# A change to a kernel

A Trainium2 kernel in raw Bass. Each change is traced through the code before it is run; then its result is given, and at the end why.

## The inputs

The reference program's inputs, by name, type and shape:

~~~text
dense_ctx: float32 [512, 16]
ids: int32 [512, 39]
tbl_0: float32 [125000, 16]
tbl_1: float32 [125000, 16]
tbl_2: float32 [125000, 16]
tbl_3: float32 [12500, 16]
tbl_4: float32 [12500, 16]
tbl_5: float32 [12500, 16]
tbl_6: float32 [125000, 16]
tbl_7: float32 [12500, 16]
tbl_8: float32 [125000, 16]
tbl_9: float32 [12500, 16]
tbl_10: float32 [1250, 16]
tbl_11: float32 [12500, 16]
tbl_12: float32 [125000, 16]
tbl_13: float32 [1000, 16]
tbl_14: float32 [12500, 16]
tbl_15: float32 [125000, 16]
tbl_16: float32 [12500, 16]
tbl_17: float32 [125000, 16]
tbl_18: float32 [125000, 16]
tbl_19: float32 [125000, 16]
tbl_20: float32 [125000, 16]
tbl_21: float32 [125000, 16]
tbl_22: float32 [125000, 16]
tbl_23: float32 [125000, 16]
tbl_24: float32 [1250, 16]
tbl_25: float32 [1000, 16]
tbl_26: float32 [1250, 16]
tbl_27: float32 [1000, 16]
tbl_28: float32 [1000, 16]
tbl_29: float32 [12500, 16]
tbl_30: float32 [12500, 16]
tbl_31: float32 [1000, 16]
tbl_32: float32 [1000, 16]
tbl_33: float32 [1000, 16]
tbl_34: float32 [1250, 16]
tbl_35: float32 [1000, 16]
tbl_36: float32 [1000, 16]
tbl_37: float32 [1000, 16]
tbl_38: float32 [12500, 16]
W_top1: float32 [400, 512]
b_top1: float32 [512]
W_top2: float32 [512, 256]
b_top2: float32 [256]
W_top3: float32 [256, 1]
L0_rec_W0: float32 [128, 1521]
L0_rec_b0: float32 [128]
L0_rec_W1: float32 [128, 4992]
L0_rec_b1: float32 [128]
L0_rec_W2: float32 [128, 4992]
L0_rec_b2: float32 [128]
~~~

## The kernel

This version passes the check below.

~~~python
from contextlib import ExitStack
import concourse.bass as bass
from concourse import mybir
B, F, D, H = 512, 39, 16, 128
P = 128
COLS = 512
TILES_PER_GROUP = COLS // P
GROUPS = B * D // COLS
TILES = GROUPS * TILES_PER_GROUP
GB = COLS // D
TB = P // D
QUARTERS = B // P
FD = F * D
J1 = F + 1
SHIFTS = F // 2 + 1
PER_BLOCK = P // F
BLOCKS = -(-SHIFTS // PER_BLOCK)
ROWS = [F * min(PER_BLOCK, SHIFTS - PER_BLOCK * b) for b in range(BLOCKS)]
PAIRS = PER_BLOCK * F
STACK = 2 * F
UNITS = COLS // H
CHUNKS = -(-F // UNITS)
WIDTH = [min(UNITS, F - UNITS * c) for c in range(CHUNKS)]
T_BANKS = 5
ACT_CHUNKS = [0, 1, 3, 5, 7, 9]
DVE_CHUNKS = [c for c in range(CHUNKS) if c not in ACT_CHUNKS]
NA, ND = len(ACT_CHUNKS), len(DVE_CHUNKS)
RED = 4
HR = H // RED
X0_COPIES = 3
W2_SLOT = 3
W2_LOADS = -(-F // W2_SLOT)
W2_SLOTS = 3
SMALL_LOADS = 8
TOP_LOADS = 6
PIECES = [(0, 3), (3, 4)]
FOLD = 8
TOP1, TOP2 = 512, 256
M1, M2 = TOP1 // P, TOP2 // P
SEL_AT = [5 + 4 * b for b in range(BLOCKS)]
PAIR_AT = [p + 4 for p in SEL_AT]
AHEAD = 15
GATHERS = (3, 2, 2, 3)
STORE_AT = 10
G_AT = 5
G_COPY_AT = 7
BIAS_AT = 5
X1_LO_AT = 37
Z0_AT = 39
SUM_AT = (1, 3, 5, 7)
def tower_program(nc, ids, tables, dense_t, pair_a, pair_b, w1, w2, b0, b1, b2,
                  top1, top_b1, top2, top_b2, top3, select, consts, out):
    f32, f32r, i32 = mybir.dt.float32, mybir.dt.float32r, mybir.dt.int32
    ALU = mybir.AluOpType
    ACT = mybir.ActivationFunctionType
    AX = mybir.AxisListType
    ctx = ExitStack()
    with ctx:
        def sb(name, shape, dt=f32):
            return ctx.enter_context(nc.sbuf_tensor(name, shape, dt))
        def pb(name, shape):
            return ctx.enter_context(nc.psum_tensor(name, shape, f32))
        def sem(name):
            return ctx.enter_context(nc.semaphore(name))
        idx = sb("idx", [P, QUARTERS * F], i32)
        emb = sb("emb", [P, 2, FD])
        emb_dram = nc.dram_tensor("emb_scratch", (B, FD), f32, kind="Internal").ap()
        rep = sb("rep", [PAIRS, COLS])
        stack = sb("stack", [STACK, COLS], f32r)
        x0t = sb("x0t", [P, TILES_PER_GROUP, J1])
        diag = sb("diag", [P, 2, TB, J1])
        pairs = sb("pairs", [PAIRS, 2, COLS])
        x1 = sb("x1", [P, COLS])
        x1_hi = sb("x1_hi", [P, COLS], f32r)
        x1_lo = sb("x1_lo", [P, COLS], f32r)
        prod = sb("prod", [P, 2, J1, H])
        x2 = sb("x2", [P, 2, H])
        G = sb("G", [P, J1, B])
        w1_hi = sb("w1_hi", [P, F * H], f32r)
        w1_lo = sb("w1_lo", [P, F * H], f32r)
        w2_ring = sb("w2_ring", [P, W2_SLOTS, W2_SLOT * H])
        w_pair = sb("w_pair", [PAIRS, BLOCKS * H])
        sel = sb("sel", [STACK, BLOCKS * PAIRS + J1], f32r)
        mask_low = sb("mask_low", [P, TB + 1])
        mask = mask_low[:, 0:TB]
        low_rows = mask_low[0:STACK, TB:TB + 1]
        z0 = sb("z0", [P, B])
        bias = sb("bias", [P, 2 + M1 + M2])
        bias16 = sb("bias16", [P, 1])
        w3 = sb("w3", [P, M2])
        flat_g = G[:, :, :].rearrange("p j b -> p (j b)")
        w1_raw = flat_g[:, 0:F * H]
        at = F * H
        pair_a_raw = flat_g[0:PAIRS, at:at + BLOCKS * H]
        at += BLOCKS * H
        pair_b_raw = flat_g[0:PAIRS, at:at + BLOCKS * H]
        at += BLOCKS * H
        sel_raw = flat_g[0:STACK, at:at + BLOCKS * PAIRS + J1]
        flat_p = prod[:, :, :, :].rearrange("p a j h -> p (a j h)")
        wt1 = flat_p[:, 0:4 * TOP1].rearrange("p (c n) -> p c n", c=4)
        wt2 = flat_p[:, 4 * TOP1:4 * TOP1 + M1 * TOP2].rearrange("p (c n) -> p c n", c=M1)
        at = 4 * TOP1 + M1 * TOP2
        h1 = flat_p[:, at:at + M1 * B].rearrange("p (c n) -> p c n", c=M1)
        at += M1 * B
        h2 = flat_p[:, at:at + M2 * B].rearrange("p (c n) -> p c n", c=M2)
        at += M2 * B
        z2 = flat_p[:, at:at + B]
        dense = flat_p[0:D, at + B:at + 2 * B]
        y = flat_p[0:1, at + 2 * B:at + 3 * B]
        t_bank = [pb(f"t_bank{i}", [P, COLS]) for i in range(T_BANKS)]
        sel_bank = pb("sel_bank", [P, COLS])
        x1_bank = pb("x1_bank", [P, COLS])
        small_bank = pb("small_bank", [P, COLS])
        g_psum = small_bank[:, 0:TB * J1].rearrange("p (b j) -> p b j", b=TB)
        x0t_psum = t_bank[(CHUNKS - 1) % T_BANKS][:, WIDTH[-1] * H:WIDTH[-1] * H + J1]
        ids_loaded = sem("ids_loaded")
        w_loaded = sem("w_loaded")
        small_loaded = sem("small_loaded")
        ones_set = sem("ones_set")
        bias16_ready = sem("bias16_ready")
        gathered = [sem(f"gathered{q}") for q in range(QUARTERS)]
        emb_stored = [sem(f"emb_stored{q}") for q in range(QUARTERS)]
        w_split_hi = sem("w_split_hi")
        w_split_lo = sem("w_split_lo")
        sel_ready = sem("sel_ready")
        w_pair_ready = sem("w_pair_ready")
        x0_loaded = sem("x0_loaded")
        stack_hi = sem("stack_hi")
        stack_lo = sem("stack_lo")
        x0t_mm = sem("x0t_mm")
        x0t_ready = sem("x0t_ready")
        sel_mm = sem("sel_mm")
        pair_ready = sem("pair_ready")
        pair_mm = sem("pair_mm")
        x1_ready = sem("x1_ready")
        x1_hi_ready = sem("x1_hi_ready")
        x1_lo_ready = sem("x1_lo_ready")
        z0_ready = sem("z0_ready")
        t_mm = sem("t_mm")
        act_scaled = sem("act_scaled")
        dve_scaled = sem("dve_scaled")
        summed = sem("summed")
        folded = sem("folded")
        diag_ready = sem("diag_ready")
        g_mm = sem("g_mm")
        g_copied = sem("g_copied")
        w2_loaded = [sem(f"w2_loaded{i}") for i in range(W2_SLOTS)]
        w2_used = sem("w2_used")
        z2_ready = sem("z2_ready")
        top_loaded = sem("top_loaded")
        top_mm = sem("top_mm")
        h_ready = sem("h_ready")
        y_ready = sem("y_ready")
        y_stored = sem("y_stored")
        block = ctx.enter_context(nc.Block())
        def scaled_before(t, c):
            tile, chunk = (t, c - T_BANKS) if c >= T_BANKS else (t - 1, c - T_BANKS + CHUNKS)
            if chunk in ACT_CHUNKS:
                return act_scaled, tile * NA + (ACT_CHUNKS.index(chunk) + 1)
            return dve_scaled, tile * ND + (DVE_CHUNKS.index(chunk) + 1)
        @block.sync
        def _(sp):
            sp.dma_start(idx[:, :].rearrange("p (q f) -> p q f", q=QUARTERS),
                         ids.rearrange("(q p) f -> p q f", p=P)).then_inc(ids_loaded, 16)
            sp.dma_start(sel_raw, select).then_inc(w_loaded, 16)
            sp.dma_start(pair_a_raw, pair_a).then_inc(w_loaded, 16)
            sp.dma_start(pair_b_raw, pair_b).then_inc(w_loaded, 16)
            sp.dma_start(w1_raw, w1).then_inc(w_loaded, 16)
            for slot in range(2):
                sp.dma_start(prod[:, slot, F, :], b1.to_broadcast([P, H])).then_inc(small_loaded, 16)
            sp.dma_start(mask_low[:, :], consts).then_inc(small_loaded, 16)
            sp.dma_start(bias[:, 0:1], b0).then_inc(small_loaded, 16)
            sp.dma_start(bias[:, 1:2], b2).then_inc(small_loaded, 16)
            sp.dma_start(bias[:, 2:2 + M1], top_b1).then_inc(small_loaded, 16)
            sp.dma_start(bias[:, 2 + M1:], top_b2).then_inc(small_loaded, 16)
            sp.dma_start(w3[:, :], top3).then_inc(small_loaded, 16)
            for i in range(W2_SLOTS):
                sp.dma_start(w2_ring[:, i, :], w2[:, i * W2_SLOT * H:(i + 1) * W2_SLOT * H]).then_inc(w2_loaded[i], 16)
            def load_x0(g):
                src = emb_dram[bass.ds(g * GB, GB), :].rearrange("b (f d) -> f b d", d=D)
                for row in range(0, PAIRS, F):
                    sp.dma_start(rep[row:row + F, :].rearrange("f (b d) -> f b d", d=D), src).then_inc(x0_loaded, 16)
            for q in range(QUARTERS):
                sp.wait_ge(emb_stored[q], 16)
                if q == 0:
                    load_x0(0)
                with sp.Fori(max(q * GROUPS // QUARTERS, 1), (q + 1) * GROUPS // QUARTERS) as g:
                    sp.wait_ge(pair_ready, g * BLOCKS)
                    sp.wait_ge(stack_lo, g)
                    load_x0(g)
            sp.wait_ge(summed, TILES * RED)
            for c in range(3):
                sp.dma_start(wt1[:, c, :], top1[c * P:(c + 1) * P, :]).then_inc(top_loaded, 16)
            sp.dma_start(wt1[0:D, 3, :], top1[3 * P:3 * P + D, :]).then_inc(top_loaded, 16)
            sp.dma_start(dense, dense_t).then_inc(top_loaded, 16)
            sp.dma_start(wt2, top2.rearrange("(c p) n -> p c n", p=P)).then_inc(top_loaded, 16)
            for i in range(W2_SLOTS, W2_LOADS):
                n = min(W2_SLOT, F - i * W2_SLOT)
                sp.wait_ge(w2_used, i - W2_SLOTS + 1)
                sp.dma_start(w2_ring[:, i % W2_SLOTS, 0:n * H],
                             w2[:, i * W2_SLOT * H:(i * W2_SLOT + n) * H]).then_inc(w2_loaded[i % W2_SLOTS], 16)
            sp.wait_ge(y_ready, 1)
            sp.dma_start(out.rearrange("b o -> o b"), y).then_inc(y_stored, 16)
            sp.wait_ge(y_stored, 16)
        @block.gpsimd
        def _(pool):
            pool.memset(x0t[:, :, :], 1.0).then_inc(ones_set, 1)
            pool.wait_ge(ids_loaded, 16)
            def gather(q, f):
                if q >= 2 and f == 0:
                    pool.wait_ge(emb_stored[q - 2], 16)
                pool.indirect_dma_start(
                    out=emb[:, q % 2, f * D:(f + 1) * D], out_offset=None, in_=tables[f],
                    in_offset=bass.IndirectOffsetOnAxis(ap=idx[:, q * F + f:q * F + f + 1], axis=0),
                ).then_inc(gathered[q], 16)
            def store(q):
                pool.wait_ge(gathered[q], 16 * F)
                pool.dma_start(emb_dram[q * P:(q + 1) * P, :], emb[:, q % 2, :]).then_inc(emb_stored[q], 16)
            def diagonal(t, slot, first):
                pool.wait_ge(x0t_ready, t + 1)
                if not first:
                    pool.wait_ge(g_mm, t - 1)
                pool.tensor_tensor(
                    diag[:, slot % 2, :, :],
                    x0t[:, slot:slot + 1, :].to_broadcast([P, TB, J1]),
                    mask.unsqueeze(2).to_broadcast([P, TB, J1]), ALU.mult).then_inc(diag_ready, 1)
            def fold(t, slot):
                ends = 2 * FOLD // UNITS
                pool.wait_ge(act_scaled, t * NA + sum(c < ends for c in ACT_CHUNKS))
                pool.wait_ge(dve_scaled, t * ND + sum(c < ends for c in DVE_CHUNKS))
                pool.tensor_tensor(prod[:, slot % 2, FOLD:2 * FOLD, :], prod[:, slot % 2, FOLD:2 * FOLD, :],
                                   prod[:, slot % 2, 0:FOLD, :], ALU.add).then_inc(folded, 1)
            for f in range(F):
                gather(0, f)
            store(0)
            pool.wait_ge(small_loaded, 16 * SMALL_LOADS)
            left = [(q, f) for q in range(1, QUARTERS) for f in range(F)]
            def gather_some(n):
                for q, f in left[:n]:
                    gather(q, f)
                del left[:n]
            gather_some(AHEAD)
            def group(g, first=False, gathers=False):
                for s in range(TILES_PER_GROUP):
                    t = g * TILES_PER_GROUP + s
                    fold(t, s)
                    diagonal(t, s, first and s < 2)
                    if gathers:
                        gather_some(GATHERS[s])
                        if t % (TILES // QUARTERS) == STORE_AT:
                            store(1 + t // (TILES // QUARTERS))
            for g in range(GROUPS - GROUPS // QUARTERS):
                group(g, first=g == 0, gathers=True)
            with pool.Fori(GROUPS - GROUPS // QUARTERS, GROUPS) as g:
                group(g)
        @block.tensor
        def _(pe):
            def select_pairs(g, b):
                if b == 0:
                    pe.wait_ge(stack_lo, g + 1)
                if not (b == 0 and isinstance(g, int) and g == 0):
                    pe.wait_ge(pair_ready, g * BLOCKS + b)
                pe.matmul(sel_bank[0:ROWS[b], :], sel[:, b * PAIRS:b * PAIRS + ROWS[b]], stack[:, :],
                          start=True, stop=True).then_inc(sel_mm, 1)
            def pair_product(g, b):
                pe.wait_ge(pair_ready, g * BLOCKS + (b + 1))
                if b == 0 and not (isinstance(g, int) and g == 0):
                    pe.wait_ge(x1_ready, g)
                pe.matmul(x1_bank[:, :], w_pair[0:ROWS[b], b * H:(b + 1) * H], pairs[0:ROWS[b], b % 2, :],
                          start=b == 0, stop=b == BLOCKS - 1).then_inc(pair_mm, 1)
            def transpose_x0(s):
                pe.matmul(x0t_psum, stack[:, s * P:(s + 1) * P], sel[:, BLOCKS * PAIRS:],
                          start=True, stop=True).then_inc(x0t_mm, 1)
            def g_product(t, slot):
                pe.wait_ge(summed, (t + 1) * RED)
                pe.wait_ge(diag_ready, t + 1)
                if not (isinstance(t, int) and t == 0):
                    pe.wait_ge(g_copied, t)
                pe.matmul(small_bank[:, 0:TB * J1], x2[:, slot % 2, :],
                          diag[:, slot % 2, :, :].rearrange("p b j -> p (b j)"),
                          start=True, stop=True).then_inc(g_mm, 1)
            def t_chunk(t, s, c, first_tile, last):
                if not (first_tile and c < T_BANKS):
                    pe.wait_ge(*scaled_before(t, c))
                if c == CHUNKS - 1 - T_BANKS:
                    pe.wait_ge(x0t_ready, TILES if last else t + TILES_PER_GROUP)
                if c == CHUNKS - 1 and not last:
                    transpose_x0(s)
                cols = slice(c * COLS, c * COLS + WIDTH[c] * H)
                acc = t_bank[c % T_BANKS][:, 0:WIDTH[c] * H]
                hi, lo = x1_hi[:, s * P:(s + 1) * P], x1_lo[:, s * P:(s + 1) * P]
                pe.matmul(acc, hi, w1_hi[:, cols], start=True, stop=False)
                pe.matmul(acc, hi, w1_lo[:, cols], start=False, stop=False)
                pe.matmul(acc, lo, w1_hi[:, cols], start=False, stop=True).then_inc(t_mm, 1)
            def group(g, first=False, last=False):
                for s in range(TILES_PER_GROUP):
                    t = g * TILES_PER_GROUP + s
                    pe.wait_ge(x1_lo_ready, g * len(PIECES) + (1 if s < 3 else 2))
                    for c in range(CHUNKS):
                        p = s * CHUNKS + c
                        t_chunk(t, s, c, first and s == 0, last)
                        if c == G_AT and not (first and s < 2):
                            g_product(t - 2, s)
                        if not last:
                            if p in SEL_AT:
                                select_pairs(g + 1, SEL_AT.index(p))
                            if p in PAIR_AT:
                                pair_product(g + 1, PAIR_AT.index(p))
            pe.wait_ge(sel_ready, 1)
            pe.wait_ge(w_pair_ready, 1)
            for b in range(BLOCKS):
                select_pairs(0, b)
                if b < TILES_PER_GROUP:
                    if b > 0:
                        pe.wait_ge(x0t_ready, b)
                    transpose_x0(b)
                if b > 0:
                    pair_product(0, b - 1)
            pair_product(0, BLOCKS - 1)
            pe.wait_ge(w_split_lo, 1)
            group(0, first=True)
            with pe.Fori(1, GROUPS - 1) as g:
                group(g)
            group(GROUPS - 1, last=True)
            g_product(TILES - 2, 0)
            g_product(TILES - 1, 1)
            pe.wait_ge(g_copied, TILES)
            for j in range(F):
                i, k = j // W2_SLOT, j % W2_SLOT
                if k == 0:
                    pe.wait_ge(w2_loaded[i % W2_SLOTS], 16 * (i // W2_SLOTS + 1))
                mm = pe.matmul(t_bank[0][:, :], w2_ring[:, i % W2_SLOTS, k * H:(k + 1) * H], G[:, j, :],
                               start=j == 0, stop=j == F - 1)
                if k == W2_SLOT - 1 or j == F - 1:
                    mm.then_inc(w2_used, 1)
            pe.wait_ge(top_loaded, 16 * TOP_LOADS)
            pe.wait_ge(z0_ready, GROUPS)
            feats = [z0[:, :], G[:, F, :], dense, z2]
            weights = [(0, P), (1, P), (3, D), (2, P)]
            for m in range(M1):
                for n in range(3):
                    w, k = weights[n]
                    pe.matmul(t_bank[1 + m][:, :], wt1[0:k, w, m * P:(m + 1) * P], feats[n],
                              start=n == 0, stop=False)
            pe.wait_ge(z2_ready, 1)
            for m in range(M1):
                pe.matmul(t_bank[1 + m][:, :], wt1[:, 2, m * P:(m + 1) * P], feats[3],
                          start=False, stop=True).then_inc(top_mm, 1)
            for m in range(M2):
                for c in range(M1):
                    pe.wait_ge(h_ready, c + 1)
                    mm = pe.matmul((sel_bank, x1_bank)[m][:, :], wt2[:, c, m * P:(m + 1) * P], h1[:, c, :],
                                   start=c == 0, stop=c == M1 - 1)
                mm.then_inc(top_mm, 1)
            for m in range(M2):
                pe.wait_ge(h_ready, M1 + m + 1)
                mm = pe.matmul(small_bank[0:1, :], w3[:, m:m + 1], h2[:, m, :], start=m == 0, stop=m == M2 - 1)
            mm.then_inc(top_mm, 1)
        @block.scalar
        def _(act):
            def copy_x0t(g, s, first):
                t = g * TILES_PER_GROUP + s
                act.wait_ge(x0t_mm, t + 1)
                if not first:
                    prev = t - TILES_PER_GROUP
                    act.wait_ge(act_scaled, (prev + 1) * NA)
                    act.wait_ge(dve_scaled, (prev + 1) * ND)
                    act.wait_ge(diag_ready, prev + 1)
                act.activation(x0t[:, s, 0:F], x0t_psum[:, 0:F], ACT.Copy).then_inc(x0t_ready, 1)
            def split_x0_hi(g, first):
                act.wait_ge(x0_loaded, (g + 1) * (16 * X0_COPIES))
                if not first:
                    act.wait_ge(x0t_mm, g * TILES_PER_GROUP)
                    act.wait_ge(sel_mm, g * BLOCKS)
                act.activation(stack[:, :], rep[0:STACK, :], ACT.Copy).then_inc(stack_hi, 1)
            def bias_x1(g, first):
                act.wait_ge(pair_mm, (g + 1) * BLOCKS)
                if not first:
                    act.wait_ge(x1_lo_ready, g * len(PIECES))
                    act.wait_ge(z0_ready, g)
                act.activation(x1[:, :], x1_bank[:, :], ACT.Identity, bias=bias[:, 0:1]).then_inc(x1_ready, 1)
            def split_x1_hi(g, i, first):
                a, b = PIECES[i]
                act.wait_ge(x1_ready, g + 1)
                if not first:
                    act.wait_ge(t_mm, (g - 1) * (TILES_PER_GROUP * CHUNKS) + b * CHUNKS)
                act.activation(x1_hi[:, a * P:b * P], x1[:, a * P:b * P], ACT.Copy).then_inc(x1_hi_ready, 1)
            def copy_g(t, g, s):
                act.wait_ge(g_mm, t + 1)
                act.activation(G[:, :, bass.ds(g * GB + s * TB, TB)].rearrange("p j b -> p b j"),
                               g_psum, ACT.Copy).then_inc(g_copied, 1)
            def scale_chunk(t, s, c, first):
                act.wait_ge(t_mm, t * CHUNKS + (c + 1))
                if c == ACT_CHUNKS[0]:
                    act.wait_ge(x0t_ready, t + 1)
                    if not (first and s < 2):
                        act.wait_ge(summed, (t - 1) * RED)
                for u in range(WIDTH[c]):
                    j = c * UNITS + u
                    last = act.activation(prod[:, s % 2, j, :], t_bank[c % T_BANKS][:, u * H:(u + 1) * H],
                                          ACT.Copy, scale=x0t[:, s, j:j + 1])
                last.then_inc(act_scaled, 1)
            def group(g, first=False, last=False):
                for s in range(TILES_PER_GROUP):
                    t = g * TILES_PER_GROUP + s
                    for c in ACT_CHUNKS:
                        scale_chunk(t, s, c, first)
                        if s == 0 and c == 1:
                            split_x1_hi(g, 1, first)
                        if c == 0:
                            if s > 0 and not last:
                                copy_x0t(g + 1, s - 1, False)
                            if s == 0 and not first:
                                copy_x0t(g, TILES_PER_GROUP - 1, False)
                        if c == G_COPY_AT and not (first and s < 2):
                            copy_g(t - 2, g if s >= 2 else g - 1, (s - 2) % TILES_PER_GROUP)
                        if not last:
                            if s == 0 and c == 1:
                                split_x0_hi(g + 1, False)
                            if s == 3 and c == BIAS_AT:
                                bias_x1(g + 1, False)
                                split_x1_hi(g + 1, 0, False)
            act.wait_ge(w_loaded, 16 * 4)
            act.activation(sel[:, :], sel_raw, ACT.Copy).then_inc(sel_ready, 1)
            act.activation(w1_hi[:, :], w1_raw, ACT.Copy).then_inc(w_split_hi, 1)
            act.wait_ge(ones_set, 1)
            act.wait_ge(small_loaded, 16 * SMALL_LOADS)
            split_x0_hi(0, True)
            for s in range(TILES_PER_GROUP):
                copy_x0t(0, s, True)
            bias_x1(0, True)
            split_x1_hi(0, 0, True)
            group(0, first=True)
            with act.Fori(1, GROUPS - 1) as g:
                group(g)
            group(GROUPS - 1, last=True)
            copy_g(TILES - 2, GROUPS - 1, 2)
            copy_g(TILES - 1, GROUPS - 1, 3)
            act.wait_ge(bias16_ready, 1)
            act.wait_ge(w2_used, W2_LOADS)
            act.activation(z2, t_bank[0][:, :], ACT.Identity, bias=bias16[:, 0:1]).then_inc(z2_ready, 1)
            for m in range(M1):
                act.wait_ge(top_mm, m + 1)
                act.activation(h1[:, m, :], t_bank[1 + m][:, :], ACT.Relu, bias=bias[:, 2 + m:3 + m]).then_inc(h_ready, 1)
            for m in range(M2):
                act.wait_ge(top_mm, M1 + m + 1)
                act.activation(h2[:, m, :], (sel_bank, x1_bank)[m][:, :], ACT.Relu,
                               bias=bias[:, 2 + M1 + m:3 + M1 + m]).then_inc(h_ready, 1)
            act.wait_ge(top_mm, M1 + M2 + 1)
            act.activation(y, small_bank[0:1, :], ACT.Copy).then_inc(y_ready, 1)
        @block.vector
        def _(dve):
            def split_x0_lo(g):
                dve.wait_ge(stack_hi, g + 1)
                dve.scalar_tensor_tensor(out=stack[:, :], in0=rep[0:STACK, :], scalar=low_rows, in1=stack[:, :],
                                         op0=ALU.mult, op1=ALU.subtract).then_inc(stack_lo, 1)
            def form_pairs(g, b, first):
                dve.wait_ge(sel_mm, g * BLOCKS + (b + 1))
                if not (first and b < 2):
                    dve.wait_ge(pair_mm, g * BLOCKS + max(b - 1, 0))
                dve.tensor_tensor(pairs[0:ROWS[b], b % 2, :], sel_bank[0:ROWS[b], :], rep[0:ROWS[b], :],
                                  ALU.mult).then_inc(pair_ready, 1)
            def split_x1_lo(g, i):
                a, b = PIECES[i]
                dve.wait_ge(x1_hi_ready, g * len(PIECES) + (i + 1))
                dve.tensor_tensor(x1_lo[:, a * P:b * P], x1[:, a * P:b * P], x1_hi[:, a * P:b * P],
                                  ALU.subtract).then_inc(x1_lo_ready, 1)
            def sum_z0(g):
                dve.wait_ge(x1_ready, g + 1)
                dve.tensor_reduce(z0[:, bass.ds(g * GB, GB)],
                                  x1[:, :].rearrange("p (b d) -> p b d", d=D), AX.X, ALU.add)\
                   .then_inc(z0_ready, 1)
            def scale_chunk(t, s, c, first):
                dve.wait_ge(t_mm, t * CHUNKS + (c + 1))
                if c == DVE_CHUNKS[0]:
                    dve.wait_ge(x0t_ready, t + 1)
                    if not (first and s < 2):
                        dve.wait_ge(summed, (t - 1) * RED)
                j, n = c * UNITS, WIDTH[c]
                dve.tensor_tensor(prod[:, s % 2, j:j + n, :],
                                  t_bank[c % T_BANKS][:, 0:n * H].rearrange("p (j h) -> p j h", h=H),
                                  x0t[:, s, j:j + n].unsqueeze(2).to_broadcast([P, n, H]),
                                  ALU.mult).then_inc(dve_scaled, 1)
            def sum_over_j(t, slot, i, first):
                if i == 0:
                    dve.wait_ge(act_scaled, (t + 1) * NA)
                    dve.wait_ge(dve_scaled, (t + 1) * ND)
                    dve.wait_ge(folded, t + 1)
                    if not first:
                        dve.wait_ge(g_mm, t - 1)
                h = slice(i * HR, (i + 1) * HR)
                dve.tensor_reduce(x2[:, slot % 2, h], prod[:, slot % 2, FOLD:, h].rearrange("p j h -> p h j"),
                                  AX.X, ALU.add).then_inc(summed, 1)
            def group(g, first=False, last=False):
                for s in range(TILES_PER_GROUP):
                    t = g * TILES_PER_GROUP + s
                    for c in range(CHUNKS):
                        p = s * CHUNKS + c
                        if c in DVE_CHUNKS:
                            scale_chunk(t, s, c, first)
                        if not last:
                            if p in SEL_AT:
                                form_pairs(g + 1, SEL_AT.index(p), False)
                            if p == 2:
                                split_x0_lo(g + 1)
                            if p == X1_LO_AT:
                                split_x1_lo(g + 1, 0)
                            if p == Z0_AT:
                                sum_z0(g + 1)
                        if p == 2:
                            split_x1_lo(g, 1)
                        if c in SUM_AT and not (first and s == 0):
                            sum_over_j(t - 1, s + 1, SUM_AT.index(c), first and s < 3)
            dve.wait_ge(w_loaded, 16 * 4)
            dve.tensor_tensor(w_pair[:, :], pair_a_raw, pair_b_raw, ALU.add).then_inc(w_pair_ready, 1)
            dve.wait_ge(w_split_hi, 1)
            dve.tensor_tensor(w1_lo[:, :], w1_raw, w1_hi[:, :], ALU.subtract).then_inc(w_split_lo, 1)
            dve.wait_ge(small_loaded, 16 * SMALL_LOADS)
            dve.tensor_scalar(bias16[:, :], bias[:, 1:2], float(D), None, ALU.mult).then_inc(bias16_ready, 1)
            split_x0_lo(0)
            for b in range(BLOCKS):
                form_pairs(0, b, True)
            split_x1_lo(0, 0)
            sum_z0(0)
            group(0, first=True)
            with dve.Fori(1, GROUPS - 1) as g:
                group(g)
            group(GROUPS - 1, last=True)
            for i in range(RED):
                sum_over_j(TILES - 1, 1, i, False)
def kernel(**inputs):
    import numpy as np
    import concourse.bacc as _bacc
    from concourse.bass_utils import run_bass_kernel_spmd as _run
    w0 = np.asarray(inputs["L0_rec_W0"]).reshape(H, F, F)
    zero = np.zeros((F, H), w0.dtype)
    def shifted(w, first):
        wide = np.concatenate([w, w], axis=1).reshape(F * 2 * F, H)
        rows = [wide[s:s + (F - 1) * (2 * F + 1) + 1:2 * F + 1] for s in range(SHIFTS)]
        if not first:
            rows[0] = zero
        rows += [zero] * (BLOCKS * PER_BLOCK - SHIFTS)
        return np.ascontiguousarray(np.stack(rows).reshape(BLOCKS, PAIRS, H).transpose(1, 0, 2)).reshape(PAIRS, BLOCKS * H)
    def by_k(w):
        return np.ascontiguousarray(np.asarray(w).reshape(H, F, H).transpose(2, 1, 0)).reshape(H, F * H)
    select = np.zeros((STACK, BLOCKS * PAIRS + J1), np.float32)
    for row, sign in ((0, -1.0), (F, 1.0)):
        for s in range(SHIFTS):
            for j in range(F):
                select[row + (j + s) % F, s * F + j] = sign
        for j in range(F):
            select[row + j, BLOCKS * PAIRS + j] = sign
    masks = np.zeros((P, TB + 1), np.float32)
    for p in range(P):
        masks[p, p // D] = 1.0
        masks[p, TB] = float(p >= F)
    arrays = {
        "ids": np.ascontiguousarray(inputs["ids"]),
        "dense_t": np.ascontiguousarray(np.asarray(inputs["dense_ctx"]).T),
        "pair_a": shifted(w0.transpose(1, 2, 0), True),
        "pair_b": shifted(w0.transpose(2, 1, 0), False),
        "w1": by_k(inputs["L0_rec_W1"]),
        "w2": by_k(inputs["L0_rec_W2"]),
        "b0": np.asarray(inputs["L0_rec_b0"]).reshape(H, 1),
        "b1": np.asarray(inputs["L0_rec_b1"]).reshape(1, H),
        "b2": np.asarray(inputs["L0_rec_b2"]).reshape(H, 1),
        "top1": np.ascontiguousarray(inputs["W_top1"]),
        "top_b1": np.ascontiguousarray(np.asarray(inputs["b_top1"]).reshape(M1, P).T),
        "top2": np.ascontiguousarray(inputs["W_top2"]),
        "top_b2": np.ascontiguousarray(np.asarray(inputs["b_top2"]).reshape(M2, P).T),
        "top3": np.ascontiguousarray(np.asarray(inputs["W_top3"]).reshape(M2, P).T),
        "select": select,
        "consts": masks,
    }
    for f in range(F):
        arrays[f"tbl_{f}"] = np.ascontiguousarray(inputs[f"tbl_{f}"])
    nc = _bacc.Bacc("TRN2", target_bir_lowering=False, num_devices=1)
    aps = {n: nc.dram_tensor(f"in_{n}", a.shape, mybir.dt.from_np(a.dtype), kind="ExternalInput").ap()
           for n, a in arrays.items()}
    out = nc.dram_tensor("out_y", (B, 1), mybir.dt.float32, kind="ExternalOutput").ap()
    tables = [aps.pop(f"tbl_{f}") for f in range(F)]
    tower_program(nc, tables=tables, out=out, **aps)
    r = _run(nc, [{f"in_{n}": a for n, a in arrays.items()}], core_ids=[0])
    return r.results[0]["out_y"]
~~~

## The check

Each version is built for the chip and then run in the instruction-level simulator with its race detector on. The run must end, and the outputs must be finite and agree with the reference within bounds. A version can fail by a data race, a semaphore race, a deadlock, NaN or inf, wrong values, a read of memory that it has not written, or a refusal by the build. The simulator fills memory that was never written with NaN and refuses most reads of bytes that still belong to an earlier tile.

## Change 1, to the kernel above

~~~diff
--- before.py
+++ after.py
@@ -17,7 +17,6 @@
 BLOCKS = -(-SHIFTS // PER_BLOCK)
 ROWS = [F * min(PER_BLOCK, SHIFTS - PER_BLOCK * b) for b in range(BLOCKS)]
 PAIRS = PER_BLOCK * F
-STACK = 2 * F
 UNITS = COLS // H
 CHUNKS = -(-F // UNITS)
 WIDTH = [min(UNITS, F - UNITS * c) for c in range(CHUNKS)]
@@ -31,14 +30,15 @@
 W2_SLOT = 3
 W2_LOADS = -(-F // W2_SLOT)
 W2_SLOTS = 3
-SMALL_LOADS = 8
+SMALL_LOADS = 9
 TOP_LOADS = 6
 PIECES = [(0, 3), (3, 4)]
 FOLD = 8
 TOP1, TOP2 = 512, 256
 M1, M2 = TOP1 // P, TOP2 // P
-SEL_AT = [5 + 4 * b for b in range(BLOCKS)]
-PAIR_AT = [p + 4 for p in SEL_AT]
+FORM_AT = [4 + 4 * b for b in range(BLOCKS)]
+PAIR_AT = [p + 3 for p in FORM_AT]
+X0T_AT = 6
 AHEAD = 15
 GATHERS = (3, 2, 2, 3)
 STORE_AT = 10
@@ -46,10 +46,10 @@
 G_COPY_AT = 7
 BIAS_AT = 5
 X1_LO_AT = 37
-Z0_AT = 39
+Z0_TILE = 1
 SUM_AT = (1, 3, 5, 7)
 def tower_program(nc, ids, tables, dense_t, pair_a, pair_b, w1, w2, b0, b1, b2,
-                  top1, top_b1, top2, top_b2, top3, select, consts, out):
+                  top1, top_b1, top2, top_b2, top3, identity, sample_mask, out):
     f32, f32r, i32 = mybir.dt.float32, mybir.dt.float32r, mybir.dt.int32
     ALU = mybir.AluOpType
     ACT = mybir.ActivationFunctionType
@@ -66,7 +66,7 @@
         emb = sb("emb", [P, 2, FD])
         emb_dram = nc.dram_tensor("emb_scratch", (B, FD), f32, kind="Internal").ap()
         rep = sb("rep", [PAIRS, COLS])
-        stack = sb("stack", [STACK, COLS], f32r)
+        shift = sb("shift", [PAIRS, 2, COLS])
         x0t = sb("x0t", [P, TILES_PER_GROUP, J1])
         diag = sb("diag", [P, 2, TB, J1])
         pairs = sb("pairs", [PAIRS, 2, COLS])
@@ -80,10 +80,8 @@
         w1_lo = sb("w1_lo", [P, F * H], f32r)
         w2_ring = sb("w2_ring", [P, W2_SLOTS, W2_SLOT * H])
         w_pair = sb("w_pair", [PAIRS, BLOCKS * H])
-        sel = sb("sel", [STACK, BLOCKS * PAIRS + J1], f32r)
-        mask_low = sb("mask_low", [P, TB + 1])
-        mask = mask_low[:, 0:TB]
-        low_rows = mask_low[0:STACK, TB:TB + 1]
+        ident = sb("ident", [F, F])
+        mask = sb("mask", [P, TB])
         z0 = sb("z0", [P, B])
         bias = sb("bias", [P, 2 + M1 + M2])
         bias16 = sb("bias16", [P, 1])
@@ -94,8 +92,6 @@
         pair_a_raw = flat_g[0:PAIRS, at:at + BLOCKS * H]
         at += BLOCKS * H
         pair_b_raw = flat_g[0:PAIRS, at:at + BLOCKS * H]
-        at += BLOCKS * H
-        sel_raw = flat_g[0:STACK, at:at + BLOCKS * PAIRS + J1]
         flat_p = prod[:, :, :, :].rearrange("p a j h -> p (a j h)")
         wt1 = flat_p[:, 0:4 * TOP1].rearrange("p (c n) -> p c n", c=4)
         wt2 = flat_p[:, 4 * TOP1:4 * TOP1 + M1 * TOP2].rearrange("p (c n) -> p c n", c=M1)
@@ -108,11 +104,11 @@
         dense = flat_p[0:D, at + B:at + 2 * B]
         y = flat_p[0:1, at + 2 * B:at + 3 * B]
         t_bank = [pb(f"t_bank{i}", [P, COLS]) for i in range(T_BANKS)]
-        sel_bank = pb("sel_bank", [P, COLS])
+        x0t_bank = pb("x0t_bank", [P, COLS])
         x1_bank = pb("x1_bank", [P, COLS])
         small_bank = pb("small_bank", [P, COLS])
         g_psum = small_bank[:, 0:TB * J1].rearrange("p (b j) -> p b j", b=TB)
-        x0t_psum = t_bank[(CHUNKS - 1) % T_BANKS][:, WIDTH[-1] * H:WIDTH[-1] * H + J1]
+        x0t_psum = x0t_bank[:, 0:TILES_PER_GROUP * F].rearrange("p (s f) -> p s f", f=F)
         ids_loaded = sem("ids_loaded")
         w_loaded = sem("w_loaded")
         small_loaded = sem("small_loaded")
@@ -122,14 +118,11 @@
         emb_stored = [sem(f"emb_stored{q}") for q in range(QUARTERS)]
         w_split_hi = sem("w_split_hi")
         w_split_lo = sem("w_split_lo")
-        sel_ready = sem("sel_ready")
         w_pair_ready = sem("w_pair_ready")
         x0_loaded = sem("x0_loaded")
-        stack_hi = sem("stack_hi")
-        stack_lo = sem("stack_lo")
+        shifted = [sem(f"shifted{i}") for i in range(2)]
         x0t_mm = sem("x0t_mm")
         x0t_ready = sem("x0t_ready")
-        sel_mm = sem("sel_mm")
         pair_ready = sem("pair_ready")
         pair_mm = sem("pair_mm")
         x1_ready = sem("x1_ready")
@@ -158,17 +151,20 @@
             if chunk in ACT_CHUNKS:
                 return act_scaled, tile * NA + (ACT_CHUNKS.index(chunk) + 1)
             return dve_scaled, tile * ND + (DVE_CHUNKS.index(chunk) + 1)
+        def slot_shifts(b):
+            return sum(ROWS[i] // F for i in range(b % 2, b + 1, 2))
+        PER_SLOT = [slot_shifts(BLOCKS - 1 - (BLOCKS - 1 + i) % 2) for i in range(2)]
         @block.sync
         def _(sp):
             sp.dma_start(idx[:, :].rearrange("p (q f) -> p q f", q=QUARTERS),
                          ids.rearrange("(q p) f -> p q f", p=P)).then_inc(ids_loaded, 16)
-            sp.dma_start(sel_raw, select).then_inc(w_loaded, 16)
             sp.dma_start(pair_a_raw, pair_a).then_inc(w_loaded, 16)
             sp.dma_start(pair_b_raw, pair_b).then_inc(w_loaded, 16)
             sp.dma_start(w1_raw, w1).then_inc(w_loaded, 16)
             for slot in range(2):
                 sp.dma_start(prod[:, slot, F, :], b1.to_broadcast([P, H])).then_inc(small_loaded, 16)
-            sp.dma_start(mask_low[:, :], consts).then_inc(small_loaded, 16)
+            sp.dma_start(mask[:, :], sample_mask).then_inc(small_loaded, 16)
+            sp.dma_start(ident[:, :], identity).then_inc(small_loaded, 16)
             sp.dma_start(bias[:, 0:1], b0).then_inc(small_loaded, 16)
             sp.dma_start(bias[:, 1:2], b2).then_inc(small_loaded, 16)
             sp.dma_start(bias[:, 2:2 + M1], top_b1).then_inc(small_loaded, 16)
@@ -180,14 +176,24 @@
                 src = emb_dram[bass.ds(g * GB, GB), :].rearrange("b (f d) -> f b d", d=D)
                 for row in range(0, PAIRS, F):
                     sp.dma_start(rep[row:row + F, :].rearrange("f (b d) -> f b d", d=D), src).then_inc(x0_loaded, 16)
+            def shift_x0(g, first):
+                sp.wait_ge(x0_loaded, (g + 1) * (16 * X0_COPIES))
+                for b in range(BLOCKS):
+                    if not (first and b < 2):
+                        sp.wait_ge(pair_ready, g * BLOCKS + max(b - 1, 0))
+                    for i in range(ROWS[b] // F):
+                        s = b * PER_BLOCK + i
+                        sp.dma_start(shift[i * F:(i + 1) * F, b % 2, :], rep[s:s + F, :]).then_inc(shifted[b % 2], 16)
             for q in range(QUARTERS):
                 sp.wait_ge(emb_stored[q], 16)
                 if q == 0:
                     load_x0(0)
+                    shift_x0(0, True)
                 with sp.Fori(max(q * GROUPS // QUARTERS, 1), (q + 1) * GROUPS // QUARTERS) as g:
                     sp.wait_ge(pair_ready, g * BLOCKS)
-                    sp.wait_ge(stack_lo, g)
+                    sp.wait_ge(x0t_mm, g)
                     load_x0(g)
+                    shift_x0(g, False)
             sp.wait_ge(summed, TILES * RED)
             for c in range(3):
                 sp.dma_start(wt1[:, c, :], top1[c * P:(c + 1) * P, :]).then_inc(top_loaded, 16)
@@ -223,13 +229,22 @@
                 pool.tensor_tensor(
                     diag[:, slot % 2, :, :],
                     x0t[:, slot:slot + 1, :].to_broadcast([P, TB, J1]),
-                    mask.unsqueeze(2).to_broadcast([P, TB, J1]), ALU.mult).then_inc(diag_ready, 1)
+                    mask[:, :].unsqueeze(2).to_broadcast([P, TB, J1]), ALU.mult).then_inc(diag_ready, 1)
             def fold(t, slot):
                 ends = 2 * FOLD // UNITS
                 pool.wait_ge(act_scaled, t * NA + sum(c < ends for c in ACT_CHUNKS))
                 pool.wait_ge(dve_scaled, t * ND + sum(c < ends for c in DVE_CHUNKS))
                 pool.tensor_tensor(prod[:, slot % 2, FOLD:2 * FOLD, :], prod[:, slot % 2, FOLD:2 * FOLD, :],
                                    prod[:, slot % 2, 0:FOLD, :], ALU.add).then_inc(folded, 1)
+            def sum_z0(g):
+                pool.wait_ge(x1_lo_ready, (g + 1) * len(PIECES))
+                by_d = x1[:, :].rearrange("p (b d) -> p b d", d=D)
+                n = D // 2
+                while n > 1:
+                    pool.tensor_tensor(by_d[:, :, 0:n], by_d[:, :, 0:n], by_d[:, :, n:2 * n], ALU.add)
+                    n //= 2
+                pool.tensor_tensor(z0[:, bass.ds(g * GB, GB)].unsqueeze(2), by_d[:, :, 0:1], by_d[:, :, 1:2],
+                                   ALU.add).then_inc(z0_ready, 1)
             for f in range(F):
                 gather(0, f)
             store(0)
@@ -245,6 +260,8 @@
                     t = g * TILES_PER_GROUP + s
                     fold(t, s)
                     diagonal(t, s, first and s < 2)
+                    if s == Z0_TILE:
+                        sum_z0(g)
                     if gathers:
                         gather_some(GATHERS[s])
                         if t % (TILES // QUARTERS) == STORE_AT:
@@ -255,22 +272,20 @@
                 group(g)
         @block.tensor
         def _(pe):
-            def select_pairs(g, b):
-                if b == 0:
-                    pe.wait_ge(stack_lo, g + 1)
-                if not (b == 0 and isinstance(g, int) and g == 0):
-                    pe.wait_ge(pair_ready, g * BLOCKS + b)
-                pe.matmul(sel_bank[0:ROWS[b], :], sel[:, b * PAIRS:b * PAIRS + ROWS[b]], stack[:, :],
-                          start=True, stop=True).then_inc(sel_mm, 1)
             def pair_product(g, b):
                 pe.wait_ge(pair_ready, g * BLOCKS + (b + 1))
                 if b == 0 and not (isinstance(g, int) and g == 0):
                     pe.wait_ge(x1_ready, g)
                 pe.matmul(x1_bank[:, :], w_pair[0:ROWS[b], b * H:(b + 1) * H], pairs[0:ROWS[b], b % 2, :],
                           start=b == 0, stop=b == BLOCKS - 1).then_inc(pair_mm, 1)
-            def transpose_x0(s):
-                pe.matmul(x0t_psum, stack[:, s * P:(s + 1) * P], sel[:, BLOCKS * PAIRS:],
-                          start=True, stop=True).then_inc(x0t_mm, 1)
+            def transpose_x0(g, first):
+                pe.wait_ge(x0_loaded, (g + 1) * (16 * X0_COPIES))
+                if not first:
+                    pe.wait_ge(x0t_ready, g * TILES_PER_GROUP)
+                for s in range(TILES_PER_GROUP):
+                    mm = pe.matmul(x0t_psum[:, s, :], rep[0:F, s * P:(s + 1) * P], ident[:, :],
+                                   start=True, stop=True)
+                mm.then_inc(x0t_mm, 1)
             def g_product(t, slot):
                 pe.wait_ge(summed, (t + 1) * RED)
                 pe.wait_ge(diag_ready, t + 1)
@@ -279,13 +294,9 @@
                 pe.matmul(small_bank[:, 0:TB * J1], x2[:, slot % 2, :],
                           diag[:, slot % 2, :, :].rearrange("p b j -> p (b j)"),
                           start=True, stop=True).then_inc(g_mm, 1)
-            def t_chunk(t, s, c, first_tile, last):
+            def t_chunk(t, s, c, first_tile):
                 if not (first_tile and c < T_BANKS):
                     pe.wait_ge(*scaled_before(t, c))
-                if c == CHUNKS - 1 - T_BANKS:
-                    pe.wait_ge(x0t_ready, TILES if last else t + TILES_PER_GROUP)
-                if c == CHUNKS - 1 and not last:
-                    transpose_x0(s)
                 cols = slice(c * COLS, c * COLS + WIDTH[c] * H)
                 acc = t_bank[c % T_BANKS][:, 0:WIDTH[c] * H]
                 hi, lo = x1_hi[:, s * P:(s + 1) * P], x1_lo[:, s * P:(s + 1) * P]
@@ -298,25 +309,19 @@
                     pe.wait_ge(x1_lo_ready, g * len(PIECES) + (1 if s < 3 else 2))
                     for c in range(CHUNKS):
                         p = s * CHUNKS + c
-                        t_chunk(t, s, c, first and s == 0, last)
+                        t_chunk(t, s, c, first and s == 0)
                         if c == G_AT and not (first and s < 2):
                             g_product(t - 2, s)
                         if not last:
-                            if p in SEL_AT:
-                                select_pairs(g + 1, SEL_AT.index(p))
+                            if p == X0T_AT:
+                                transpose_x0(g + 1, False)
                             if p in PAIR_AT:
                                 pair_product(g + 1, PAIR_AT.index(p))
-            pe.wait_ge(sel_ready, 1)
+            pe.wait_ge(small_loaded, 16 * SMALL_LOADS)
+            transpose_x0(0, True)
             pe.wait_ge(w_pair_ready, 1)
             for b in range(BLOCKS):
-                select_pairs(0, b)
-                if b < TILES_PER_GROUP:
-                    if b > 0:
-                        pe.wait_ge(x0t_ready, b)
-                    transpose_x0(b)
-                if b > 0:
-                    pair_product(0, b - 1)
-            pair_product(0, BLOCKS - 1)
+                pair_product(0, b)
             pe.wait_ge(w_split_lo, 1)
             group(0, first=True)
             with pe.Fori(1, GROUPS - 1) as g:
@@ -349,7 +354,7 @@
             for m in range(M2):
                 for c in range(M1):
                     pe.wait_ge(h_ready, c + 1)
-                    mm = pe.matmul((sel_bank, x1_bank)[m][:, :], wt2[:, c, m * P:(m + 1) * P], h1[:, c, :],
+                    mm = pe.matmul((x0t_bank, x1_bank)[m][:, :], wt2[:, c, m * P:(m + 1) * P], h1[:, c, :],
                                    start=c == 0, stop=c == M1 - 1)
                 mm.then_inc(top_mm, 1)
             for m in range(M2):
@@ -360,19 +365,13 @@
         def _(act):
             def copy_x0t(g, s, first):
                 t = g * TILES_PER_GROUP + s
-                act.wait_ge(x0t_mm, t + 1)
+                act.wait_ge(x0t_mm, g + 1)
                 if not first:
                     prev = t - TILES_PER_GROUP
                     act.wait_ge(act_scaled, (prev + 1) * NA)
                     act.wait_ge(dve_scaled, (prev + 1) * ND)
                     act.wait_ge(diag_ready, prev + 1)
-                act.activation(x0t[:, s, 0:F], x0t_psum[:, 0:F], ACT.Copy).then_inc(x0t_ready, 1)
-            def split_x0_hi(g, first):
-                act.wait_ge(x0_loaded, (g + 1) * (16 * X0_COPIES))
-                if not first:
-                    act.wait_ge(x0t_mm, g * TILES_PER_GROUP)
-                    act.wait_ge(sel_mm, g * BLOCKS)
-                act.activation(stack[:, :], rep[0:STACK, :], ACT.Copy).then_inc(stack_hi, 1)
+                act.activation(x0t[:, s, 0:F], x0t_psum[:, s, :], ACT.Copy).then_inc(x0t_ready, 1)
             def bias_x1(g, first):
                 act.wait_ge(pair_mm, (g + 1) * BLOCKS)
                 if not first:
@@ -415,17 +414,13 @@
                         if c == G_COPY_AT and not (first and s < 2):
                             copy_g(t - 2, g if s >= 2 else g - 1, (s - 2) % TILES_PER_GROUP)
                         if not last:
-                            if s == 0 and c == 1:
-                                split_x0_hi(g + 1, False)
                             if s == 3 and c == BIAS_AT:
                                 bias_x1(g + 1, False)
                                 split_x1_hi(g + 1, 0, False)
-            act.wait_ge(w_loaded, 16 * 4)
-            act.activation(sel[:, :], sel_raw, ACT.Copy).then_inc(sel_ready, 1)
+            act.wait_ge(w_loaded, 16 * 3)
             act.activation(w1_hi[:, :], w1_raw, ACT.Copy).then_inc(w_split_hi, 1)
             act.wait_ge(ones_set, 1)
             act.wait_ge(small_loaded, 16 * SMALL_LOADS)
-            split_x0_hi(0, True)
             for s in range(TILES_PER_GROUP):
                 copy_x0t(0, s, True)
             bias_x1(0, True)
@@ -444,32 +439,23 @@
                 act.activation(h1[:, m, :], t_bank[1 + m][:, :], ACT.Relu, bias=bias[:, 2 + m:3 + m]).then_inc(h_ready, 1)
             for m in range(M2):
                 act.wait_ge(top_mm, M1 + m + 1)
-                act.activation(h2[:, m, :], (sel_bank, x1_bank)[m][:, :], ACT.Relu,
+                act.activation(h2[:, m, :], (x0t_bank, x1_bank)[m][:, :], ACT.Relu,
                                bias=bias[:, 2 + M1 + m:3 + M1 + m]).then_inc(h_ready, 1)
             act.wait_ge(top_mm, M1 + M2 + 1)
             act.activation(y, small_bank[0:1, :], ACT.Copy).then_inc(y_ready, 1)
         @block.vector
         def _(dve):
-            def split_x0_lo(g):
-                dve.wait_ge(stack_hi, g + 1)
-                dve.scalar_tensor_tensor(out=stack[:, :], in0=rep[0:STACK, :], scalar=low_rows, in1=stack[:, :],
-                                         op0=ALU.mult, op1=ALU.subtract).then_inc(stack_lo, 1)
             def form_pairs(g, b, first):
-                dve.wait_ge(sel_mm, g * BLOCKS + (b + 1))
+                dve.wait_ge(shifted[b % 2], g * (16 * PER_SLOT[b % 2]) + 16 * slot_shifts(b))
                 if not (first and b < 2):
                     dve.wait_ge(pair_mm, g * BLOCKS + max(b - 1, 0))
-                dve.tensor_tensor(pairs[0:ROWS[b], b % 2, :], sel_bank[0:ROWS[b], :], rep[0:ROWS[b], :],
+                dve.tensor_tensor(pairs[0:ROWS[b], b % 2, :], shift[0:ROWS[b], b % 2, :], rep[0:ROWS[b], :],
                                   ALU.mult).then_inc(pair_ready, 1)
             def split_x1_lo(g, i):
                 a, b = PIECES[i]
                 dve.wait_ge(x1_hi_ready, g * len(PIECES) + (i + 1))
                 dve.tensor_tensor(x1_lo[:, a * P:b * P], x1[:, a * P:b * P], x1_hi[:, a * P:b * P],
                                   ALU.subtract).then_inc(x1_lo_ready, 1)
-            def sum_z0(g):
-                dve.wait_ge(x1_ready, g + 1)
-                dve.tensor_reduce(z0[:, bass.ds(g * GB, GB)],
-                                  x1[:, :].rearrange("p (b d) -> p b d", d=D), AX.X, ALU.add)\
-                   .then_inc(z0_ready, 1)
             def scale_chunk(t, s, c, first):
                 dve.wait_ge(t_mm, t * CHUNKS + (c + 1))
                 if c == DVE_CHUNKS[0]:
@@ -499,29 +485,23 @@
                         if c in DVE_CHUNKS:
                             scale_chunk(t, s, c, first)
                         if not last:
-                            if p in SEL_AT:
-                                form_pairs(g + 1, SEL_AT.index(p), False)
-                            if p == 2:
-                                split_x0_lo(g + 1)
+                            if p in FORM_AT:
+                                form_pairs(g + 1, FORM_AT.index(p), False)
                             if p == X1_LO_AT:
                                 split_x1_lo(g + 1, 0)
-                            if p == Z0_AT:
-                                sum_z0(g + 1)
                         if p == 2:
                             split_x1_lo(g, 1)
                         if c in SUM_AT and not (first and s == 0):
                             sum_over_j(t - 1, s + 1, SUM_AT.index(c), first and s < 3)
-            dve.wait_ge(w_loaded, 16 * 4)
+            dve.wait_ge(w_loaded, 16 * 3)
             dve.tensor_tensor(w_pair[:, :], pair_a_raw, pair_b_raw, ALU.add).then_inc(w_pair_ready, 1)
             dve.wait_ge(w_split_hi, 1)
             dve.tensor_tensor(w1_lo[:, :], w1_raw, w1_hi[:, :], ALU.subtract).then_inc(w_split_lo, 1)
             dve.wait_ge(small_loaded, 16 * SMALL_LOADS)
             dve.tensor_scalar(bias16[:, :], bias[:, 1:2], float(D), None, ALU.mult).then_inc(bias16_ready, 1)
-            split_x0_lo(0)
             for b in range(BLOCKS):
                 form_pairs(0, b, True)
             split_x1_lo(0, 0)
-            sum_z0(0)
             group(0, first=True)
             with dve.Fori(1, GROUPS - 1) as g:
                 group(g)
@@ -543,17 +523,7 @@
         return np.ascontiguousarray(np.stack(rows).reshape(BLOCKS, PAIRS, H).transpose(1, 0, 2)).reshape(PAIRS, BLOCKS * H)
     def by_k(w):
         return np.ascontiguousarray(np.asarray(w).reshape(H, F, H).transpose(2, 1, 0)).reshape(H, F * H)
-    select = np.zeros((STACK, BLOCKS * PAIRS + J1), np.float32)
-    for row, sign in ((0, -1.0), (F, 1.0)):
-        for s in range(SHIFTS):
-            for j in range(F):
-                select[row + (j + s) % F, s * F + j] = sign
-        for j in range(F):
-            select[row + j, BLOCKS * PAIRS + j] = sign
-    masks = np.zeros((P, TB + 1), np.float32)
-    for p in range(P):
-        masks[p, p // D] = 1.0
-        masks[p, TB] = float(p >= F)
+    sample_mask = np.repeat(np.eye(TB, dtype=np.float32), D, axis=0)
     arrays = {
         "ids": np.ascontiguousarray(inputs["ids"]),
         "dense_t": np.ascontiguousarray(np.asarray(inputs["dense_ctx"]).T),
@@ -569,8 +539,8 @@
         "top2": np.ascontiguousarray(inputs["W_top2"]),
         "top_b2": np.ascontiguousarray(np.asarray(inputs["b_top2"]).reshape(M2, P).T),
         "top3": np.ascontiguousarray(np.asarray(inputs["W_top3"]).reshape(M2, P).T),
-        "select": select,
-        "consts": masks,
+        "identity": np.eye(F, dtype=np.float32),
+        "sample_mask": sample_mask,
     }
     for f in range(F):
         arrays[f"tbl_{f}"] = np.ascontiguousarray(inputs[f"tbl_{f}"])
~~~

### Trace

1. The diff in order.
- Constants: `STACK` and `SEL_AT` go; `SMALL_LOADS` becomes 9; `FORM_AT` = 4,8,…,28; `PAIR_AT` = 7,…,31; `X0T_AT` = 6; `Z0_TILE` = 1.
- Buffers: `stack`, `sel`, `sel_raw` and `mask_low` go; `shift` [117,2,512], `ident` [39,39] and `mask` [128,8] come.
- PSUM: `sel_bank` becomes `x0t_bank`; `x0t_psum` moves there from a t_bank tail.
- Semaphores: `sel_ready`, `stack_hi`, `stack_lo`, `sel_mm` go; `shifted[2]` comes; `x0t_mm` counts groups.
- SP: loses the select load, gains the identity load and `shift_x0`; the guard on `load_x0` changes.
- Pool: gains `sum_z0`, a halving tree in place on `x1`.
- PE: one `transpose_x0` of four matmuls per group; `select_pairs` and the `x0t_ready` wait in `t_chunk` go.
- ACT: `split_x0_hi` goes. DVE: `split_x0_lo` and `sum_z0` go; `form_pairs` reads `shift`.
- Host: new identity and mask arrays.

2. Names and counts. Small loads: two b1, mask, ident, b0, b2, top_b1, top_b2, w3 = 9. `w_loaded` has pair_a, pair_b, w1 = 3, and both readers wait 48. `identity` and `sample_mask` match the parameters, and repeat(eye(8),16) gives mask[p, p//16] = 1 as before. SBUF per partition changes by +4096+156+32 and −2048−3436−36, a shrink. PSUM stays at 5+3 banks.

3. Values of the shifts. F=39, SHIFTS=20, BLOCKS=7, ROWS = 117 six times, then 78. `rep[s:s + F, :]` reaches row 19+38 = 57 of 117, and row r of `rep` holds field r mod 39. So shift row i·39+j is x0[(j+s)%39] with s = 3b+i, which is what the selection matrix produced. Block 6 uses s = 18, 19 and writes 78 rows; `form_pairs` reads exactly ROWS[6] = 78. Every row read has been written. The DVE inputs both start at partition 0.

4. Counts on `shifted`. Slot 0: 3,3,3,2 = 11; slot 1: 9. PER_SLOT[0] = slot_shifts(6) = 11; PER_SLOT[1]: 6−7%2 = 5, giving 9. For group 1, b=2 the wait is 176+96, exactly the DMAs up to there. Can a later block's partial completion meet an earlier wait? Block b+2 is issued after `sp.wait_ge(pair_ready, g * BLOCKS + max(b - 1, 0))`, for b=2 that is 7g+1: block 0 was formed, so its full count had arrived. For b=0 and b=1 of the next group the wait is 7g, covering blocks 5 and 6. The same waits protect `shift` against overwriting. The Trainium skill's DMA page warns about two in-flight DMAs on one semaphore; here the three together are awaited in full, so no partial sum suffices.

5. `rep` reuse. Readers of group g−1: `form_pairs`, the shift DMAs, the transposes. `load_x0(g)` waits `pair_ready` ≥ 7g, and each form awaited its shift DMAs; `x0t_mm` ≥ g covers PE. RAW: SP waits `x0_loaded` ≥ 48(g+1) before shifting, PE waits the same, and DVE is ordered through `shifted`. Load g+1 cannot fill group g's count because it is issued after that count was met by SP and, through `x0t_mm`, by PE.

6. Transpose bank. Four outputs of 39 columns occupy 156 of 512 columns. Each has start=True, but none accumulates, so clearing bits of the bank harms nothing. Only the last increments; the TensorE page states that MATMULs complete in program order. Overwrite: `pe.wait_ge(x0t_ready, g * TILES_PER_GROUP)` waits for all four copies of group g−1; ACT waits `x0t_mm` ≥ g+1. No PE write meets an ACT read. The top layer reuses the bank after `h_ready`, which follows every copy on ACT.

7. Removed waits. The old `x0t_ready` wait in `t_chunk` protected the t_bank tail that no longer exists; `scaled_before` still guards the product area. Startup: ident through `small_loaded` 144, rep through `x0_loaded` 48. The `x0t` ones column still goes through `ones_set`.

8. Deadlock? Take group g in the loop. PE at p=6 needs copy(g,3), done by ACT after chunk 0 of the same group, and `load_x0(g+1)`, which needs only counts of the previous group. ACT's copy(g+1,0) at s=1 needs PE p=6, already passed. DVE forms at p=4, PE multiplies at p=7; form b=2 at p=12 needs pair_mm +1 from p=7. PE at p=31 precedes `bias_x1` at p=35. Group 4's load needs store(1) at t=10, by when 15+27 = 42 gathers are issued. At startup SP's b=2 waits for pair 0, formed after DVE's splits, which need nothing from SP beyond early loads. No circle.

9. `sum_z0` on Pool against other engines. It waits `x1_lo_ready` ≥ 2(g+1): both low pieces done, hence both high pieces; nothing else reads `x1`. The next writer, `bias_x1(g+1)`, waits `z0_ready` ≥ g+1, raised at tile 4g+1, before ACT's p=35. PE waits 16, and all 16 groups run. The tree 8, 4, 2, then 1 sums 16 values into [P,32,1]. All operands are SBUF.

10. Inside the tree: does step n=4 read bytes that step n=8 wrote, with no wait between? Yes, through `by_d`. Elsewhere own-engine waits are explicit, such as DVE on `summed`. DVE and ACT pipelines do need those. On Pool, the Trainium skill's GPSIMD page says core k serves its own 16 partitions and starts N+1 once its share of N is finished; stale reads are described for partitions that a different core wrote. Here each partition reads only itself, so program order on that core orders the chain. The same page distinguishes landed from pushed writes only for completion signalling, which leaves some doubt about how strictly a detector views the chain.

11. Weighing. Slots, counts, banks and waits all close. The riskiest new access is the unguarded in-place Pool chain, ordered by same-partition execution on one core; next is the reuse of `shift`, closed by the `pair_ready` wait in `shift_x0`. The forecast is a pass, with a data race on the Pool chain as the remaining risk.

Verdict before the run: it passes the check (chance of passing: 66 in 100).

### Result

The version failed with a data race.

~~~text
RaceCondition: Single-core race (core 0)
READ(x1) without proper synchronization with prior op WRITE(x1) which is Pool instruction #69, but this READ is only synchronized with Pool instructions through #63.
Prior Instruction I-568 :  PL TensorTensor wait:S[x1_lo_ready]>=2 out=[dt.float32@x1_set:[[512, 128], [16, 32], [1, 8]]] in=[dt.float32@x1_set:[[512, 128], [16, 32], [1, 8]], dt.float32@x1_set+8:[[512, 128], [16, 32], [1, 8]]] op=AluOpType.add 
Current Instruction I-569 :  PL TensorTensor out=[dt.float32@x1_set:[[512, 128], [16, 32], [1, 4]]] in=[dt.float32@x1_set:[[512, 128], [16, 32], [1, 4]], dt.float32@x1_set+4:[[512, 128], [16, 32], [1, 4]]] op=AluOpType.add 
~~~

## Trying a fix

I-568 is the halving step n=8 of `sum_z0(0)`: it waits `x1_lo_ready` >= 2 and writes the first 8 of every 16 elements of `x1`. I-569 is the n=4 step. It carries no wait and reads elements 0 to 7, all written by I-568, which is Pool #69; the read is synchronized only through #63. The change's line `pool.tensor_tensor(by_d[:, :, 0:n], ...)` has no `then_inc`, and nothing in the `while` waits. Step 10 saw this read and wrongly accepted program order. The same gap lies between n=4 and n=2, and between n=2 and the write of `z0`. Each of these three reads needs a wait on the previous step's completion. A new semaphore, three per group, supplies it and leaves the `z0_ready` counts alone. `fold` and `diagonal` read no unawaited Pool result.

~~~diff
--- before.py
+++ after.py
@@ -130,4 +130,5 @@
         x1_lo_ready = sem("x1_lo_ready")
         z0_ready = sem("z0_ready")
+        z0_halved = sem("z0_halved")
         t_mm = sem("t_mm")
         act_scaled = sem("act_scaled")
@@ -240,8 +241,9 @@
                 pool.wait_ge(x1_lo_ready, (g + 1) * len(PIECES))
                 by_d = x1[:, :].rearrange("p (b d) -> p b d", d=D)
-                n = D // 2
-                while n > 1:
-                    pool.tensor_tensor(by_d[:, :, 0:n], by_d[:, :, 0:n], by_d[:, :, n:2 * n], ALU.add)
-                    n //= 2
+                halves = (D // 2, D // 4, D // 8)
+                for i, n in enumerate(halves):
+                    pool.tensor_tensor(by_d[:, :, 0:n], by_d[:, :, 0:n], by_d[:, :, n:2 * n],
+                                       ALU.add).then_inc(z0_halved, 1)
+                    pool.wait_ge(z0_halved, g * len(halves) + (i + 1))
                 pool.tensor_tensor(z0[:, bass.ds(g * GB, GB)].unsqueeze(2), by_d[:, :, 0:1], by_d[:, :, 1:2],
                                    ALU.add).then_inc(z0_ready, 1)
~~~

Steps 8, 4 and 2 raise `z0_halved` to 3g+1, 3g+2 and 3g+3, and Pool awaits each value before the next read, so all three gaps close. The last step then covers the whole chain for `z0_ready`, on which `bias_x1` waits. Pool waits only on its own issued work, so no circle arises. Recounting `shifted`, `rep` and the transpose bank finds no second fault; one the early stop hid remains the main risk. Chance of passing: 88 in 100.

The patched version passed the check.

The run confirms that the chain with three awaited adds per group passes the whole check; the patched version was not run on a chip. The patch cures the fault by real order. No run tested each of the three waits alone. It gives up the overlap in which a Q7 core could start the next add while other cores still finish the last one; the tree stays on Pool. The code shows no other place to mend.

## Why change 1 failed

The deciding rule comes from the message: Pool program order does not order a Pool read after a Pool write. Completion of the write has to be awaited, also when both instructions are issued by one engine and touch the same partitions.

Before the change the sum was one `tensor_reduce` on DVE, which read `x1` and wrote only `z0`. It left no intermediate in `x1` to reread, so its `x1_ready` wait sufficed.

Chip harm is open. Operands start at partition 0, so each Q7 core rereads only its own partitions. The Trainium skill's GPSIMD page measures stale reads only across cores, but it also separates a write pushed from a write landed.

The trace in hindsight. Step 10 found the right place and closed it wrongly: "program order on that core orders the chain". It took the GPSIMD page's warning about a different core as permission for the same core. What that page says is that completion holds back only what waits on the semaphore.

The printed code pointed that way. Engines wait on their own semaphores before touching bytes they used earlier: ACT waits `act_scaled` in `copy_x0t`, and DVE waits `dve_scaled` in `sum_over_j`. The tree had no such wait; the patched version has one after each halving.

Step 11 repeated the fault with "Slots, counts, banks and waits all close", since the waits in the chain did not. It named the chain as the remaining risk yet forecast a pass. The other counts hold on recount: 11 and 9 shifts per slot, 42 gathers by tile 10, 156 PSUM columns.

To carry over. When one raw Bass instruction is replaced by a chain on one engine, look for an increment and a wait between each write and the next read of the same bytes. On Pool, shared partitions and program order do not satisfy the race detector.
